# A change to a kernel

A Trainium2 kernel in Tile for eight cores. Each change is traced through the code before it is run; then its result is given, and at the end why.

## The inputs

From the reference program:

~~~python
kernel_name = 'mk_macaron_d1_jaxref_r8_a7ddfe'
_drawn_inputs = setup_float32
def setup_float32(seed: int=0):
    np.random.seed(seed)
    _w = jnp.asarray
    def _L0_attn_setup():
        import jax, jax.numpy as jnp
        import numpy as np
        H = 32
        DN = 128
        DR = 64
        DV = 128
        DQ = DN + DR
        HID = 512
        NEG_INF = -1e+30
        key = jax.random.key(0)
        k0, k1, k2, k3 = jax.random.split(key, 4)
        B, S = (4, 128)
        hidden_states = jax.random.normal(k0, (B, S, HID), dtype=jnp.float32)
        wq = jax.random.normal(k1, (HID, H * DQ), dtype=jnp.float32) * 0.02
        wkv = jax.random.normal(k2, (HID, H * (DN + DV) + DR), dtype=jnp.float32) * 0.02
        wo = jax.random.normal(k3, (H * DV, HID), dtype=jnp.float32) * 0.02
        return {'hidden_states': hidden_states, 'wq': wq, 'wkv': wkv, 'wo': wo}
    _L0_attn_in = _L0_attn_setup()
    def _L0_ffn_setup():
        import jax, jax.numpy as jnp
        import numpy as np
        BATCH, SEQ, D = (2, 256, 512)
        K, TOPK, RANK = (64, 16, 16)
        ALPHA = 32.0
        SCALING = ALPHA / RANK
        key = jax.random.key(0)
        k1, k2, k3, k4 = jax.random.split(key, 4)
        x = jax.random.normal(k1, (BATCH, SEQ, D), dtype=jnp.float32)
        A = jax.random.normal(k2, (K, RANK, D), dtype=jnp.float32) * 0.02
        B = jax.random.normal(k3, (K, D, RANK), dtype=jnp.float32) * 0.02
        Wr = jax.random.normal(k4, (K, D), dtype=jnp.float32) * 0.02
        return {'x': x, 'A': A, 'B': B, 'Wr': Wr}
    _L0_ffn_in = _L0_ffn_setup()
    _d = {'L0_attn_hidden_states': _L0_attn_in['hidden_states'], 'L0_attn_wq': _L0_attn_in['wq'], 'L0_attn_wkv': _L0_attn_in['wkv'], 'L0_attn_wo': _L0_attn_in['wo'], 'L0_ffn_A': _L0_ffn_in['A'], 'L0_ffn_B': _L0_ffn_in['B'], 'L0_ffn_Wr': _L0_ffn_in['Wr']}
    _x0 = _d['L0_attn_hidden_states']
    _d['L0_attn_hidden_states'] = jax.random.normal(jax.random.fold_in(jax.random.key(0), 1), (4, 256, 512), dtype=_x0.dtype)
    del _x0
    return _d
def setup_float32(seed=0):
    import zlib
    import numpy as np
    out = dict(_drawn_inputs(seed))
    spreads = {}
    factors = {'L0_attn_wq': 4.189, 'L0_ffn_A': 2.73, 'L0_ffn_Wr': 2.896}
    for name, (base, spread) in spreads.items():
        noise = np.random.default_rng([zlib.crc32(name.encode()), seed]).standard_normal(out[name].shape)
        drawn = base * np.exp(spread * noise) if base else spread * noise
        out[name] = jnp.asarray(drawn.astype(out[name].dtype))
    for name, factor in factors.items():
        out[name] = (out[name] * factor).astype(out[name].dtype)
    return out
def setup_inputs():
    return {k: jnp.asarray(v).astype(jnp.bfloat16) for k, v in setup_float32(0).items()}
~~~

## The kernel

This version passes the check below.

~~~python
from concourse import mybir, bass
from concourse.libnrt import PhysicalAddress, get_dma_mask_from_physical, logical_to_physical_core_id
BF = mybir.dt.bfloat16
F32 = mybir.dt.float32
AF = mybir.ActivationFunctionType
ALU = mybir.AluOpType
ENG = mybir.EngineType
NEG = -3.0e38
BIG = 1.0e30
H = 16
def input_shard_spec():
    return {
        "L0_attn_hidden_states": (("core_a", "core_b"), "hbm", None),
        "L0_attn_wq": (None, "hbm"),
        "L0_attn_wo": ("hbm", None),
    }
def _phys(arm, rank):
    return logical_to_physical_core_id(arm.logical - arm.logical % 8 + rank, arm.node_id_4, trn_type="TRN2")
def _peer(arm, rank):
    ph = _phys(arm, rank)
    return PhysicalAddress.from_phys(ph, node_id=arm.node_id_4), get_dma_mask_from_physical(arm.pa.phys, ph)
def _engines_to(arm, src, dst):
    return bin(get_dma_mask_from_physical(_phys(arm, src), _phys(arm, dst))).count("1")
def kernel(tc, ins, outs):
    nc = tc.nc
    out = outs[0]
    x_d = ins["L0_attn_hidden_states"]
    wq_d = ins["L0_attn_wq"]
    wkv_d = ins["L0_attn_wkv"]
    wo_d = ins["L0_attn_wo"]
    a_d = ins["L0_ffn_A"]
    b_d = ins["L0_ffn_B"]
    wr_d = ins["L0_ffn_Wr"]
    with tc.sbuf_pool(name="const", bufs=1) as cp, tc.sbuf_pool(name="work", bufs=3) as wp, tc.psum_pool(name="ps", bufs=1) as pa:
        x_sb = cp.tile([128, 512], BF, name="x_sb")
        x1 = cp.tile([128, 512], F32, name="x1")
        x2 = cp.tile([128, 512], F32, name="x2")
        a_sb = cp.tile([128, 8, 512], BF, name="a_sb")
        at = cp.tile([128, 8, 4, 128], BF, name="at")
        b_raw = cp.tile([128, 256, 16], BF, name="b_raw")
        b2 = cp.tile([128, 8, 512], BF, name="b2")
        wr_sb = cp.tile([64, 512], BF, name="wr_sb")
        wrT = cp.tile([128, 4, 64], BF, name="wrT")
        wq = cp.tile([128, 4, H, 192], BF, name="wq")
        wk = cp.tile([128, 4, H * 128], BF, name="wk")
        wv = cp.tile([128, 4, H * 128], BF, name="wv")
        wo = cp.tile([128, H, 512], BF, name="wo")
        ident = cp.tile([128, 128], BF, name="ident")
        mask = cp.tile([128, 384], F32, name="mask")
        epst = cp.tile([128, 1], F32, name="epst")
        xnT = cp.tile([128, 2, 4, 128], BF, name="xnT")
        attnT = cp.tile([128, H, 256], BF, name="attnT")
        part = cp.tile([128, 512], BF, name="part")
        recv = cp.tile([128, 512], BF, name="recv")
        gath = cp.tile([128, 2, 8, 256], BF, name="gath")
        nc.sync.dma_start(out=x_sb[:], in_=x_d.rearrange("o t d -> (o t) d"))
        nc.scalar.dma_start(out=wr_sb[:], in_=wr_d[:, :])
        a_v = a_d.rearrange("k (rh rr) d -> rh k rr d", rh=2)
        for rh in range(2):
            nc.sync.dma_start(out=a_sb[64 * rh:64 * rh + 64], in_=a_v[rh])
        b_v = b_d.rearrange("k (dh d) r -> dh k (d r)", dh=2)
        for dh in range(2):
            nc.sync.dma_start(out=b_raw[64 * dh:64 * dh + 64].rearrange("p d r -> p (d r)"), in_=b_v[dh])
        par_sp = nc.sync.snap(nc.sync.partition_id() % 2)
        par_act = nc.scalar.snap(nc.scalar.partition_id() % 2)
        par_dve = nc.vector.snap(nc.vector.partition_id() % 2)
        wq_v = wq_d.rearrange("(c p) (h e) -> p c h e", p=128, e=192)
        wkv_v = wkv_d.rearrange("(c p) e -> p c e", p=128)
        wo_v = wo_d.rearrange("(h p) e -> p h e", p=128)
        for g in range(4):
            hs = slice(4 * g, 4 * g + 4)
            nc.sync.dma_start(out=wq[:, :, hs, :], in_=wq_v[:, :, hs, :])
            nc.sync.dma_start(out=wk[:, :, 512 * g:512 * g + 512], in_=wkv_v[:, :, bass.ds(par_sp * 2048 + 512 * g, 512)])
            nc.sync.dma_start(out=wv[:, :, 512 * g:512 * g + 512], in_=wkv_v[:, :, bass.ds(par_sp * 2048 + (4096 + 512 * g), 512)])
            nc.sync.dma_start(out=wo[:, hs, :], in_=wo_v[:, hs, :])
        nc.gpsimd.memset(ident[:], 0.0)
        nc.gpsimd.affine_select(out=ident[:], in_=ident[:], compare_op=ALU.not_equal, fill=1.0, base=0,
                                pattern=[[-1, 128]], channel_multiplier=1)
        nc.vector.memset(epst[:], 1e-5)
        nc.scalar.preload_act_table_set("natural_log_exp_and_others")
        nc.gpsimd.memset(gath[:], 0.0)
        nc.gpsimd.memset(mask[:], 0.0)
        for o in (0, 256):
            nc.gpsimd.affine_select(out=mask[:, o:o + 128], in_=mask[:, o:o + 128], compare_op=ALU.is_ge, fill=BIG,
                                    base=0, pattern=[[-1, 128]], channel_multiplier=1)
        def layernorm(dst, src):
            st = wp.tile([128, 6], F32, name="ln_st")
            mv = wp.tile([128, 2], F32, name="ln_mv")
            rs = wp.tile([128, 1], F32, name="ln_rs")
            nc.vector.bn_stats(st[:], src)
            nc.vector.bn_aggr(mv[:], st[:])
            nc.scalar.activation(rs[:], mv[:, 1:2], AF.Ln, bias=epst[:])
            nc.scalar.activation(rs[:], rs[:], AF.Exp, scale=-0.5)
            nc.vector.tensor_scalar(dst, src, mv[:, 0:1], rs[:], op0=ALU.subtract, op1=ALU.mult)
        def transpose_tok(dst, src, copy):
            ps = pa.tile([128, 4, 128], BF, name="ps_x", tag="tr")
            for c in range(4):
                nc.tensor.transpose(ps[:, c, :], src[:, 128 * c:128 * c + 128], ident[:])
            copy(dst, ps[:])
        def route(x_in):
            xn = wp.tile([128, 512], BF, name="xn")
            xt = wp.tile([128, 4, 128], BF, name="xt")
            layernorm(xn[:], x_in)
            transpose_tok(xt[:], xn, nc.vector.tensor_copy)
            pss = pa.tile([128, 64], F32, name="ps_sc", tag="sc", bufs=2)
            for c in range(4):
                nc.tensor.matmul(pss[:], xt[:, c, :], wrT[:, c, :], start=c == 0, stop=c == 3)
            m1 = wp.tile([128, 8], F32, name="m1")
            m2 = wp.tile([128, 8], F32, name="m2")
            s1 = wp.tile([128, 64], F32, name="s1")
            s2 = wp.tile([128, 64], F32, name="s2")
            nm = wp.tile([128, 1], F32, name="nm")
            e = wp.tile([128, 64], F32, name="e")
            g = wp.tile([128, 2, 64], BF, name="g")
            sm = wp.tile([128, 1], F32, name="sm")
            rs = wp.tile([128, 1], F32, name="rs")
            nc.vector.max(m1[:], pss[:])
            nc.vector.tensor_scalar(nm[:], m1[:, 0:1], -1.0, None, op0=ALU.mult)
            nc.vector.match_replace(s1[:], m1[:], pss[:], NEG)
            nc.scalar.activation(e[:], pss[:], AF.Exp, bias=nm[:])
            nc.vector.max(m2[:], s1[:])
            nc.vector.match_replace(s2[:], m2[:], s1[:], NEG)
            nc.vector.scalar_tensor_tensor(g[:, 0, :], s2[:], NEG, e[:], op0=ALU.is_le, op1=ALU.mult, accum_out=sm[:])
            nc.vector.tensor_copy(g[:, 1, :], g[:, 0, :])
            nc.vector.reciprocal(rs[:], sm[:])
            return xt, g, rs
        def gates_T(g):
            psg = pa.tile([128, 128], BF, name="ps_g", tag="acc")
            nc.tensor.transpose(psg[:], g[:].rearrange("p a b -> p (a b)"), ident[:])
            gt = wp.tile([128, 128], BF, name="gt")
            nc.scalar.copy(gt[:], psg[:])
            return gt
        def hidden(xt, gt):
            hg = wp.tile([128, 8, 128], BF, name="hg")
            for q in range(2):
                psh = pa.tile([128, 4, 128], F32, name="ps_h", tag="mm", bufs=2)
                for r in range(4):
                    for c in range(4):
                        nc.tensor.matmul(psh[:, r, :], at[:, 4 * q + r, c, :], xt[:, c, :], start=c == 0, stop=c == 3)
                nc.vector.tensor_tensor(hg[:, 4 * q:4 * q + 4, :], psh[:], gt[:, None, :].broadcast_to([128, 4, 128]), op=ALU.mult)
            return hg
        with tc.collective(replica_groups=[list(range(8))], shared_outs=[xnT[:], recv[:], gath[:]], sems=4) as cc:
            ps = pa.tile([128, 4, 64], BF, name="ps_wr", tag="tr")
            for c in range(4):
                nc.tensor.transpose(ps[:, c, :], wr_sb[:, 128 * c:128 * c + 128], ident[0:64, 0:64])
            nc.vector.tensor_copy(wrT[:], ps[:])
            xt, g, rs = route(x_sb[:])
            for r in range(0, 8, 2):
                ps = pa.tile([128, 2, 4, 128], BF, name="ps_a", tag=("tr", "acc")[r // 2 % 2])
                for rr in range(2):
                    for c in range(4):
                        nc.tensor.transpose(ps[:, rr, c, :], a_sb[:, r + rr, 128 * c:128 * c + 128], ident[:])
                (nc.vector.tensor_copy if r % 4 else nc.scalar.copy)(at[:, r:r + 2], ps[:])
            gt = gates_T(g)
            hg = hidden(xt, gt)
            for r in range(0, 8, 2):
                for dh in range(2):
                    psb = pa.tile([128, 2, 256], F32, name="ps_b", tag=("mm", "sc")[dh], bufs=2)
                    dp = slice(64 * dh, 64 * dh + 64)
                    for rr in range(2):
                        for rh in range(2):
                            nc.tensor.matmul(psb[64 * rh:64 * rh + 64, rr, :], ident[dp, dp], b_raw[dp, :, 8 * rh + r + rr],
                                             start=True, stop=True)
                    (nc.vector.tensor_copy if dh else nc.scalar.copy)(b2[:, r:r + 2, 256 * dh:256 * dh + 256], psb[:])
            pso = pa.tile([128, 512], F32, name="ps_o", tag="mm", bufs=2)
            for r in range(8):
                nc.tensor.matmul(pso[:], hg[:, r, :], b2[:, r, :], start=r == 0, stop=r == 7)
            nc.vector.scalar_tensor_tensor(x1[:], pso[:], rs[:], x_sb[:], op0=ALU.mult, op1=ALU.add)
            xn = wp.tile([128, 512], BF, name="xn")
            layernorm(xn[:], x1[:])
            transpose_tok(xnT[:, bass.ds(par_act, 1), :, :], xn, nc.scalar.copy)
            for arm in tc.SwitchCoreId([ENG.Pool], n=512):
                r = arm.logical % 8
                pe, msk = _peer(arm, r ^ 1)
                cc.remote_dma(xnT[:, r & 1], xnT[:, r & 1], remote_sem=cc.sems[0], pid=pe.pnc,
                              routing_id=pe.rid, dma_engine_mask=msk)
            cc.wait_inc(cc.sems[0], 16, acquire=[xnT[:]])
            pswo = pa.tile([128, 2, 512], F32, name="pswo")
            qT, kT, vT, psV, pn_of, pT_of = {}, {}, {}, {}, {}, {}
            def proj_q(p):
                qT[p] = wp.tile([128, 2, 256], BF, name="qT")
                ps = pa.tile([128, 2, 256], F32, name="ps_q", tag="mm", bufs=2)
                for hh in range(2):
                    for c in range(4):
                        nc.tensor.matmul(ps[:, hh, :], wq[:, c, 2 * p + hh, 0:128], xnT[:, :, c, :], start=c == 0, stop=c == 3)
                nc.scalar.activation(qT[p][:], ps[:], AF.Copy, scale=-(192.0 ** -0.5))
            def proj_k(p):
                kT[p] = wp.tile([128, 2, 256], BF, name="kT")
                ps = pa.tile([128, 2, 256], F32, name="ps_k", tag="mm", bufs=2)
                for hh in range(2):
                    h = 2 * p + hh
                    for c in range(4):
                        nc.tensor.matmul(ps[:, hh, :], wk[:, c, 128 * h:128 * h + 128], xnT[:, :, c, :], start=c == 0, stop=c == 3)
                nc.scalar.copy(kT[p][:], ps[:])
            def proj_v(q, t, part_):
                if part_ == 0:
                    vT[q, t] = wp.tile([128, 512], BF, name=f"v{t}", bufs=2)
                    psV[t] = pa.tile([128, 512], F32, name="ps_v", tag="mm", bufs=2)
                for c in (0, 1) if part_ == 0 else (2, 3):
                    nc.tensor.matmul(psV[t][:], xnT[:, t, c, :], wv[:, c, 512 * q:512 * q + 512], start=c == 0, stop=c == 3)
                if part_:
                    nc.scalar.copy(vT[q, t][:], psV[t][:])
            QS = (slice(0, 128), slice(128, 384))
            def scores(h):
                p, hh = divmod(h, 2)
                pss = pa.tile([128, 384], F32, name="ps_s", tag="sc", bufs=2)
                nc.tensor.matmul(pss[:, 0:128], qT[p][:, hh, 0:128], kT[p][:, hh, 0:128], start=True, stop=True)
                nc.tensor.matmul(pss[:, 128:384], qT[p][:, hh, 128:256], kT[p][:, hh, :], start=True, stop=True)
                mn = wp.tile([128, 2], F32, name="mn")
                su = wp.tile([128, 2], F32, name="su")
                ri = wp.tile([128, 2], F32, name="ri")
                pr = wp.tile([128, 384], BF, name="pr")
                pn = pn_of[h] = wp.tile([128, 384], BF, name="pn")
                for qi, sl in enumerate(QS):
                    nc.vector.tensor_tensor_reduce(pss[:, sl], pss[:, sl], mask[:, sl], 1.0, 3.0e38,
                                                   op0=ALU.add, op1=ALU.min, accum_out=mn[:, qi:qi + 1])
                for qi, sl in enumerate(QS):
                    nc.scalar.activation(pr[:, sl], pss[:, sl], AF.Exp, bias=mn[:, qi:qi + 1], scale=-1.0,
                                         accum_out=su[:, qi:qi + 1])
                nc.vector.reciprocal(ri[:], su[:])
                for qi, sl in enumerate(QS):
                    nc.vector.tensor_scalar(pn[:, sl], pr[:, sl], ri[:, qi:qi + 1], None, op0=ALU.mult)
            def transp(h):
                pst = pa.tile([128, 384], BF, name="ps_t", tag="tr")
                for b in range(3):
                    nc.tensor.transpose(pst[:, 128 * b:128 * b + 128], pn_of[h][:, 128 * b:128 * b + 128], ident[:])
                pT_of[h] = wp.tile([128, 384], BF, name="pT")
                nc.vector.tensor_copy(pT_of[h][:], pst[:])
            def pv(h):
                q, hv = h // 4, (h % 4) * 128
                psa = pa.tile([128, 256], F32, name="ps_at", tag="acc")
                nc.tensor.matmul(psa[:], vT[q, 0][:, hv:hv + 128], pT_of[h][:, 0:256], start=True, stop=False)
                nc.tensor.matmul(psa[:, 128:256], vT[q, 1][:, hv:hv + 128], pT_of[h][:, 256:384], start=False, stop=True)
                nc.vector.tensor_copy(attnT[:, h, :], psa[:])
            def wo_mm(h):
                for t in range(2):
                    nc.tensor.matmul(pswo[:, t, :], attnT[:, h, 128 * t:128 * t + 128], wo[:, h, :], start=h == 0, stop=h == H - 1)
            with tc.manual_schedule(engines={ENG.PE}):
                proj_q(0)
                proj_k(0)
                scores(0)
                proj_v(0, 0, 0)
                proj_v(0, 0, 1)
                scores(1)
                proj_v(0, 1, 0)
                proj_v(0, 1, 1)
                proj_q(1)
                proj_k(1)
                for i in range(H):
                    if i + 2 < H:
                        scores(i + 2)
                    transp(i)
                    p = i // 2 + 2
                    if p < H // 2:
                        (proj_k if i % 2 else proj_q)(p)
                    pv(i)
                    if i // 4 < 3:
                        proj_v(i // 4 + 1, i % 4 // 2, i % 2)
                    if i:
                        wo_mm(i - 1)
                wo_mm(H - 1)
            own = wp.tile([128, 512], F32, name="own")
            nc.scalar.copy(part[:], pswo[:, bass.ds(1 - par_act, 1), :])
            nc.vector.tensor_tensor(own[:], x1[:], pswo[:, bass.ds(par_dve, 1), :], op=ALU.add)
            for arm in tc.SwitchCoreId([ENG.Pool], n=512):
                pe, msk = _peer(arm, arm.logical % 8 ^ 1)
                cc.remote_dma(recv[:], part[:], remote_sem=cc.sems[1], pid=pe.pnc, routing_id=pe.rid, dma_engine_mask=msk)
            cc.wait_inc(cc.sems[1], 16, acquire=[recv[:]])
            nc.vector.tensor_tensor(x2[:], own[:], recv[:], op=ALU.add)
            xt, g, rs = route(x2[:])
            gt = gates_T(g)
            hg = hidden(xt, gt)
            out_v = out.rearrange("b (t p) d -> p (b t) d", p=128)
            for hf in range(2):
                cs = slice(256 * hf, 256 * hf + 256)
                pso = pa.tile([128, 256], F32, name="ps_o", tag="mm", bufs=2)
                for r in range(8):
                    nc.tensor.matmul(pso[:], hg[:, r, :], b2[:, r, cs], start=r == 0, stop=r == 7)
                nc.vector.scalar_tensor_tensor(gath[:, hf, 0, :], pso[:], rs[:], x2[:, cs], op0=ALU.mult, op1=ALU.add)
            for hf in range(2):
                for arm in tc.SwitchCoreId([ENG.Pool], n=512):
                    r = arm.logical % 8
                    if r:
                        pe, msk = _peer(arm, 0)
                        cc.remote_dma(gath[:, hf, r, :], gath[:, hf, 0, :], remote_sem=cc.sems[2 + hf], pid=pe.pnc,
                                      routing_id=pe.rid, dma_engine_mask=msk)
                    else:
                        cc.wait_inc(cc.sems[2 + hf], sum(_engines_to(arm, q, 0) for q in range(1, 8)), acquire=[gath[:, hf]])
            for hf in range(2):
                nc.sync.dma_start(out=out_v[:, :, 256 * hf:256 * hf + 256], in_=gath[:, hf])
~~~

## The check

Each version is built for the chip and then run in the instruction-level simulator with its race detector on. The run must end, and the outputs must be finite and agree with the reference within bounds. A version can fail by a data race, a semaphore race, a deadlock, NaN or inf, wrong values, a read of memory that it has not written, or a refusal by the build. The simulator fills memory that was never written with NaN and refuses most reads of bytes that still belong to an earlier tile. Tile gives a tile its slot at its first write; tiles of one tag take their slots in the order in which the code first writes them, while other ready work may be reordered; a deadlock over slots is found when the kernel is built.

## Change 1, to the kernel above

~~~diff
--- before.py
+++ after.py
@@ -10,9 +10,11 @@
 H = 16
 def input_shard_spec():
     return {
-        "L0_attn_hidden_states": (("core_a", "core_b"), "hbm", None),
+        "L0_attn_hidden_states": (("core_a", "core_b"), None, None),
         "L0_attn_wq": (None, "hbm"),
         "L0_attn_wo": ("hbm", None),
+        "L0_ffn_A": (None, "hbm", None),
+        "L0_ffn_B": (None, None, "hbm"),
     }
 def _phys(arm, rank):
     return logical_to_physical_core_id(arm.logical - arm.logical % 8 + rank, arm.node_id_4, trn_type="TRN2")
@@ -31,14 +33,15 @@
     a_d = ins["L0_ffn_A"]
     b_d = ins["L0_ffn_B"]
     wr_d = ins["L0_ffn_Wr"]
+    NB = 512 * 8 - 4
     with tc.sbuf_pool(name="const", bufs=1) as cp, tc.sbuf_pool(name="work", bufs=3) as wp, tc.psum_pool(name="ps", bufs=1) as pa:
-        x_sb = cp.tile([128, 512], BF, name="x_sb")
-        x1 = cp.tile([128, 512], F32, name="x1")
+        x_sb = cp.tile([128, 2, 512], BF, name="x_sb")
+        xo = cp.tile([128, 2, 512], F32, name="xo")
+        x1 = cp.tile([128, 2, 512], F32, name="x1")
         x2 = cp.tile([128, 512], F32, name="x2")
-        a_sb = cp.tile([128, 8, 512], BF, name="a_sb")
-        at = cp.tile([128, 8, 4, 128], BF, name="at")
-        b_raw = cp.tile([128, 256, 16], BF, name="b_raw")
-        b2 = cp.tile([128, 8, 512], BF, name="b2")
+        a_sb = cp.tile([128, 4, 512], BF, name="a_sb")
+        at = [cp.tile([128, 4, 4, 128], BF, name=f"at{i}") for i in range(2)]
+        bt = [cp.tile([128, 512 * 8], BF, name=f"bt{i}") for i in range(2)]
         wr_sb = cp.tile([64, 512], BF, name="wr_sb")
         wrT = cp.tile([128, 4, 64], BF, name="wrT")
         wq = cp.tile([128, 4, H, 192], BF, name="wq")
@@ -48,41 +51,43 @@
         ident = cp.tile([128, 128], BF, name="ident")
         mask = cp.tile([128, 384], F32, name="mask")
         epst = cp.tile([128, 1], F32, name="epst")
+        scr = cp.tile([1, 1], BF, name="scr")
         xnT = cp.tile([128, 2, 4, 128], BF, name="xnT")
-        attnT = cp.tile([128, H, 256], BF, name="attnT")
+        attnT = [cp.tile([128, 256], BF, name=f"attnT{h}") for h in range(H)]
+        part1 = [cp.tile([128, 512], BF, name=f"part1_{i}") for i in range(2)]
+        recv1 = [cp.tile([128, 512], BF, name=f"recv1_{i}") for i in range(2)]
         part = cp.tile([128, 512], BF, name="part")
         recv = cp.tile([128, 512], BF, name="recv")
         gath = cp.tile([128, 2, 8, 256], BF, name="gath")
-        nc.sync.dma_start(out=x_sb[:], in_=x_d.rearrange("o t d -> (o t) d"))
+        x_v = x_d.rearrange("o (t p) d -> p (o t) d", p=128)
+        nc.sync.dma_start(out=x_sb[:, 0], in_=x_v[:, 0])
+        nc.scalar.dma_start(out=x_sb[:, 1], in_=x_v[:, 1])
         nc.scalar.dma_start(out=wr_sb[:], in_=wr_d[:, :])
         a_v = a_d.rearrange("k (rh rr) d -> rh k rr d", rh=2)
         for rh in range(2):
             nc.sync.dma_start(out=a_sb[64 * rh:64 * rh + 64], in_=a_v[rh])
-        b_v = b_d.rearrange("k (dh d) r -> dh k (d r)", dh=2)
-        for dh in range(2):
-            nc.sync.dma_start(out=b_raw[64 * dh:64 * dh + 64].rearrange("p d r -> p (d r)"), in_=b_v[dh])
+        b_v = b_d.rearrange("k d r -> k (d r)")
+        for rh in range(2):
+            nc.sync.dma_start(out=bt[0][64 * rh:64 * rh + 64, 0:NB], in_=b_v[:, 4 * rh:4 * rh + NB])
         par_sp = nc.sync.snap(nc.sync.partition_id() % 2)
-        par_act = nc.scalar.snap(nc.scalar.partition_id() % 2)
+        par_pe = nc.tensor.snap(nc.tensor.partition_id() % 2)
         par_dve = nc.vector.snap(nc.vector.partition_id() % 2)
         wq_v = wq_d.rearrange("(c p) (h e) -> p c h e", p=128, e=192)
         wkv_v = wkv_d.rearrange("(c p) e -> p c e", p=128)
         wo_v = wo_d.rearrange("(h p) e -> p h e", p=128)
-        for g in range(4):
+        def load(g, what):
             hs = slice(4 * g, 4 * g + 4)
-            nc.sync.dma_start(out=wq[:, :, hs, :], in_=wq_v[:, :, hs, :])
-            nc.sync.dma_start(out=wk[:, :, 512 * g:512 * g + 512], in_=wkv_v[:, :, bass.ds(par_sp * 2048 + 512 * g, 512)])
-            nc.sync.dma_start(out=wv[:, :, 512 * g:512 * g + 512], in_=wkv_v[:, :, bass.ds(par_sp * 2048 + (4096 + 512 * g), 512)])
-            nc.sync.dma_start(out=wo[:, hs, :], in_=wo_v[:, hs, :])
-        nc.gpsimd.memset(ident[:], 0.0)
-        nc.gpsimd.affine_select(out=ident[:], in_=ident[:], compare_op=ALU.not_equal, fill=1.0, base=0,
-                                pattern=[[-1, 128]], channel_multiplier=1)
-        nc.vector.memset(epst[:], 1e-5)
-        nc.scalar.preload_act_table_set("natural_log_exp_and_others")
-        nc.gpsimd.memset(gath[:], 0.0)
-        nc.gpsimd.memset(mask[:], 0.0)
-        for o in (0, 256):
-            nc.gpsimd.affine_select(out=mask[:, o:o + 128], in_=mask[:, o:o + 128], compare_op=ALU.is_ge, fill=BIG,
-                                    base=0, pattern=[[-1, 128]], channel_multiplier=1)
+            cs = slice(512 * g, 512 * g + 512)
+            if what == "v":
+                nc.sync.dma_start(out=wv[:, :, cs], in_=wkv_v[:, :, bass.ds(par_sp * 2048 + (4096 + 512 * g), 512)])
+            elif what == "q":
+                nc.sync.dma_start(out=wq[:, :, hs, :], in_=wq_v[:, :, hs, :])
+            elif what == "k":
+                nc.sync.dma_start(out=wk[:, :, cs], in_=wkv_v[:, :, bass.ds(par_sp * 2048 + 512 * g, 512)])
+            else:
+                nc.sync.dma_start(out=wo[:, hs, :], in_=wo_v[:, hs, :])
+        for what in "vqk":
+            load(0, what)
         def layernorm(dst, src):
             st = wp.tile([128, 6], F32, name="ln_st")
             mv = wp.tile([128, 2], F32, name="ln_mv")
@@ -92,19 +97,12 @@
             nc.scalar.activation(rs[:], mv[:, 1:2], AF.Ln, bias=epst[:])
             nc.scalar.activation(rs[:], rs[:], AF.Exp, scale=-0.5)
             nc.vector.tensor_scalar(dst, src, mv[:, 0:1], rs[:], op0=ALU.subtract, op1=ALU.mult)
-        def transpose_tok(dst, src, copy):
-            ps = pa.tile([128, 4, 128], BF, name="ps_x", tag="tr")
+        def transpose_tok(dst, src, copy, tag="tr"):
+            ps = pa.tile([128, 4, 128], BF, name="ps_x", tag=tag)
             for c in range(4):
                 nc.tensor.transpose(ps[:, c, :], src[:, 128 * c:128 * c + 128], ident[:])
             copy(dst, ps[:])
-        def route(x_in):
-            xn = wp.tile([128, 512], BF, name="xn")
-            xt = wp.tile([128, 4, 128], BF, name="xt")
-            layernorm(xn[:], x_in)
-            transpose_tok(xt[:], xn, nc.vector.tensor_copy)
-            pss = pa.tile([128, 64], F32, name="ps_sc", tag="sc", bufs=2)
-            for c in range(4):
-                nc.tensor.matmul(pss[:], xt[:, c, :], wrT[:, c, :], start=c == 0, stop=c == 3)
+        def topk(pss):
             m1 = wp.tile([128, 8], F32, name="m1")
             m2 = wp.tile([128, 8], F32, name="m2")
             s1 = wp.tile([128, 64], F32, name="s1")
@@ -114,68 +112,97 @@
             g = wp.tile([128, 2, 64], BF, name="g")
             sm = wp.tile([128, 1], F32, name="sm")
             rs = wp.tile([128, 1], F32, name="rs")
-            nc.vector.max(m1[:], pss[:])
+            nc.vector.max(m1[:], pss)
             nc.vector.tensor_scalar(nm[:], m1[:, 0:1], -1.0, None, op0=ALU.mult)
-            nc.vector.match_replace(s1[:], m1[:], pss[:], NEG)
-            nc.scalar.activation(e[:], pss[:], AF.Exp, bias=nm[:])
+            nc.vector.match_replace(s1[:], m1[:], pss, NEG)
+            nc.scalar.activation(e[:], pss, AF.Exp, bias=nm[:])
             nc.vector.max(m2[:], s1[:])
             nc.vector.match_replace(s2[:], m2[:], s1[:], NEG)
             nc.vector.scalar_tensor_tensor(g[:, 0, :], s2[:], NEG, e[:], op0=ALU.is_le, op1=ALU.mult, accum_out=sm[:])
             nc.vector.tensor_copy(g[:, 1, :], g[:, 0, :])
             nc.vector.reciprocal(rs[:], sm[:])
-            return xt, g, rs
-        def gates_T(g):
-            psg = pa.tile([128, 128], BF, name="ps_g", tag="acc")
-            nc.tensor.transpose(psg[:], g[:].rearrange("p a b -> p (a b)"), ident[:])
-            gt = wp.tile([128, 128], BF, name="gt")
-            nc.scalar.copy(gt[:], psg[:])
-            return gt
-        def hidden(xt, gt):
-            hg = wp.tile([128, 8, 128], BF, name="hg")
-            for q in range(2):
-                psh = pa.tile([128, 4, 128], F32, name="ps_h", tag="mm", bufs=2)
-                for r in range(4):
-                    for c in range(4):
-                        nc.tensor.matmul(psh[:, r, :], at[:, 4 * q + r, c, :], xt[:, c, :], start=c == 0, stop=c == 3)
-                nc.vector.tensor_tensor(hg[:, 4 * q:4 * q + 4, :], psh[:], gt[:, None, :].broadcast_to([128, 4, 128]), op=ALU.mult)
-            return hg
-        with tc.collective(replica_groups=[list(range(8))], shared_outs=[xnT[:], recv[:], gath[:]], sems=4) as cc:
-            ps = pa.tile([128, 4, 64], BF, name="ps_wr", tag="tr")
+            return g, rs
+        def router(xt):
+            pss = pa.tile([128, 64], F32, name="ps_sc", tag="sc", bufs=2)
+            for c in range(4):
+                nc.tensor.matmul(pss[:], xt[c], wrT[:, c, :], start=c == 0, stop=c == 3)
+            return pss
+        nc.vector.memset(gath[:], 0.0)
+        shared = [recv1[0][:], recv1[1][:], recv[:], gath[:], at[1][:], bt[1][:]]
+        with tc.manual_schedule(engines={ENG.PE, ENG.Pool}), \
+                tc.collective(replica_groups=[list(range(8))], shared_outs=shared, sems=6) as cc:
+            def to_peer(pairs, sem):
+                for arm in tc.SwitchCoreId([ENG.Pool], n=512):
+                    pe, msk = _peer(arm, arm.logical % 8 ^ 1)
+                    for dst, src in pairs:
+                        cc.remote_dma(dst, src, remote_sem=cc.sems[sem], pid=pe.pnc, routing_id=pe.rid, dma_engine_mask=msk)
+                cc.wait_inc(cc.sems[sem], 16 * len(pairs), acquire=[dst for dst, _ in pairs])
+            nc.gpsimd.memset(ident[:], 0.0)
+            nc.gpsimd.affine_select(out=ident[:], in_=ident[:], compare_op=ALU.not_equal, fill=1.0, base=0,
+                                    pattern=[[-1, 128]], channel_multiplier=1)
+            nc.vector.memset(epst[:], 1e-5)
+            nc.scalar.preload_act_table_set("natural_log_exp_and_others")
+            nc.gpsimd.memset(mask[:], 0.0)
+            for o in (0, 256):
+                nc.gpsimd.affine_select(out=mask[:, o:o + 128], in_=mask[:, o:o + 128], compare_op=ALU.is_ge, fill=BIG,
+                                        base=0, pattern=[[-1, 128]], channel_multiplier=1)
+            xt = wp.tile([128, 4, 256], BF, name="xt1", bufs=1)
+            xns = []
+            for t in range(2):
+                xn = wp.tile([128, 512], BF, name="xn")
+                layernorm(xn[:], x_sb[:, t])
+                xns.append(xn)
+            ps = pa.tile([128, 4, 64], BF, name="ps_wr", tag="mm", bufs=2)
             for c in range(4):
                 nc.tensor.transpose(ps[:, c, :], wr_sb[:, 128 * c:128 * c + 128], ident[0:64, 0:64])
-            nc.vector.tensor_copy(wrT[:], ps[:])
-            xt, g, rs = route(x_sb[:])
-            for r in range(0, 8, 2):
+            nc.scalar.copy(wrT[:], ps[:])
+            for t in range(2):
+                transpose_tok(xt[:, :, 128 * t:128 * t + 128], xns[t], nc.scalar.copy, ("tr", "acc")[t])
+            pss = [router([xt[:, c, 128 * t:128 * t + 128] for c in range(4)]) for t in range(2)]
+            grs = [topk(p[:]) for p in pss]
+            for r in range(0, 4, 2):
                 ps = pa.tile([128, 2, 4, 128], BF, name="ps_a", tag=("tr", "acc")[r // 2 % 2])
                 for rr in range(2):
                     for c in range(4):
                         nc.tensor.transpose(ps[:, rr, c, :], a_sb[:, r + rr, 128 * c:128 * c + 128], ident[:])
-                (nc.vector.tensor_copy if r % 4 else nc.scalar.copy)(at[:, r:r + 2], ps[:])
-            gt = gates_T(g)
-            hg = hidden(xt, gt)
-            for r in range(0, 8, 2):
-                for dh in range(2):
-                    psb = pa.tile([128, 2, 256], F32, name="ps_b", tag=("mm", "sc")[dh], bufs=2)
-                    dp = slice(64 * dh, 64 * dh + 64)
-                    for rr in range(2):
-                        for rh in range(2):
-                            nc.tensor.matmul(psb[64 * rh:64 * rh + 64, rr, :], ident[dp, dp], b_raw[dp, :, 8 * rh + r + rr],
-                                             start=True, stop=True)
-                    (nc.vector.tensor_copy if dh else nc.scalar.copy)(b2[:, r:r + 2, 256 * dh:256 * dh + 256], psb[:])
-            pso = pa.tile([128, 512], F32, name="ps_o", tag="mm", bufs=2)
-            for r in range(8):
-                nc.tensor.matmul(pso[:], hg[:, r, :], b2[:, r, :], start=r == 0, stop=r == 7)
-            nc.vector.scalar_tensor_tensor(x1[:], pso[:], rs[:], x_sb[:], op0=ALU.mult, op1=ALU.add)
-            xn = wp.tile([128, 512], BF, name="xn")
-            layernorm(xn[:], x1[:])
-            transpose_tok(xnT[:, bass.ds(par_act, 1), :, :], xn, nc.scalar.copy)
-            for arm in tc.SwitchCoreId([ENG.Pool], n=512):
-                r = arm.logical % 8
-                pe, msk = _peer(arm, r ^ 1)
-                cc.remote_dma(xnT[:, r & 1], xnT[:, r & 1], remote_sem=cc.sems[0], pid=pe.pnc,
-                              routing_id=pe.rid, dma_engine_mask=msk)
-            cc.wait_inc(cc.sems[0], 16, acquire=[xnT[:]])
-            pswo = pa.tile([128, 2, 512], F32, name="pswo")
+                nc.scalar.copy(at[0][:, r:r + 2], ps[:])
+            psh = []
+            for q in range(2):
+                psh.append(pa.tile([128, 2, 256], F32, name="ps_h", tag="mm", bufs=2))
+                for r in range(2):
+                    for c in range(4):
+                        nc.tensor.matmul(psh[q][:, r, :], at[0][:, 2 * q + r, c, :], xt[:, c, :], start=c == 0, stop=c == 3)
+            psg = pa.tile([128, 256], BF, name="ps_g", tag="tr")
+            gt = wp.tile([128, 256], BF, name="gt1", bufs=1)
+            for t in range(2):
+                nc.tensor.transpose(psg[:, 128 * t:128 * t + 128], grs[t][0][:].rearrange("p a b -> p (a b)"), ident[:])
+            nc.scalar.copy(gt[:], psg[:])
+            hg = wp.tile([128, 4, 256], BF, name="hg1", bufs=1)
+            for q in range(2):
+                nc.vector.tensor_tensor(hg[:, 2 * q:2 * q + 2, :], psh[q][:], gt[:, None, :].broadcast_to([128, 2, 256]), op=ALU.mult)
+            b_r = [bt[i][:].rearrange("p (d r) -> p r d", r=8) for i in range(2)]
+            for t in range(2):
+                pso = pa.tile([128, 512], F32, name="ps_o", tag="sc", bufs=2)
+                for r in range(4):
+                    nc.tensor.matmul(pso[:], hg[:, r, 128 * t:128 * t + 128], b_r[0][:, r, :], start=r == 0, stop=r == 3)
+                rs = grs[t][1]
+                nc.scalar.activation(part1[t][:], pso[:], AF.Copy, scale=rs[:])
+                nc.vector.scalar_tensor_tensor(xo[:, t], pso[:], rs[:], x_sb[:, t], op0=ALU.mult, op1=ALU.add)
+                to_peer([(recv1[t][:], part1[t][:])], t)
+            nc.gpsimd.memset(wo[0:1, 0, 0:1], 0.0)
+            load(0, "o")
+            for g in range(1, 4):
+                for what in "qkvo":
+                    load(g, what)
+            for t in range(2):
+                nc.vector.tensor_tensor(x1[:, t], xo[:, t], recv1[t][:], op=ALU.add)
+                xn = wp.tile([128, 512], BF, name="xn")
+                layernorm(xn[:], x1[:, t])
+                transpose_tok(xnT[:, t], xn, nc.scalar.copy, ("tr", "acc")[t])
+            nc.gpsimd.tensor_copy(scr[:], wo[0:1, H - 1, 0:1])
+            to_peer([(at[1][:], at[0][:]), (bt[1][:, 0:NB], bt[0][:, 0:NB])], 2)
+            ps_peer = pa.tile([128, 512], F32, name="ps_peer")
+            ps_own = pa.tile([128, 512], F32, name="ps_own")
             qT, kT, vT, psV, pn_of, pT_of = {}, {}, {}, {}, {}, {}
             def proj_q(p):
                 qT[p] = wp.tile([128, 2, 256], BF, name="qT")
@@ -231,60 +258,82 @@
                 psa = pa.tile([128, 256], F32, name="ps_at", tag="acc")
                 nc.tensor.matmul(psa[:], vT[q, 0][:, hv:hv + 128], pT_of[h][:, 0:256], start=True, stop=False)
                 nc.tensor.matmul(psa[:, 128:256], vT[q, 1][:, hv:hv + 128], pT_of[h][:, 256:384], start=False, stop=True)
-                nc.vector.tensor_copy(attnT[:, h, :], psa[:])
-            def wo_mm(h):
-                for t in range(2):
-                    nc.tensor.matmul(pswo[:, t, :], attnT[:, h, 128 * t:128 * t + 128], wo[:, h, :], start=h == 0, stop=h == H - 1)
-            with tc.manual_schedule(engines={ENG.PE}):
-                proj_q(0)
-                proj_k(0)
-                scores(0)
-                proj_v(0, 0, 0)
-                proj_v(0, 0, 1)
-                scores(1)
-                proj_v(0, 1, 0)
-                proj_v(0, 1, 1)
-                proj_q(1)
-                proj_k(1)
-                for i in range(H):
-                    if i + 2 < H:
-                        scores(i + 2)
-                    transp(i)
-                    p = i // 2 + 2
-                    if p < H // 2:
-                        (proj_k if i % 2 else proj_q)(p)
-                    pv(i)
-                    if i // 4 < 3:
-                        proj_v(i // 4 + 1, i % 4 // 2, i % 2)
-                    if i:
-                        wo_mm(i - 1)
-                wo_mm(H - 1)
-            own = wp.tile([128, 512], F32, name="own")
-            nc.scalar.copy(part[:], pswo[:, bass.ds(1 - par_act, 1), :])
-            nc.vector.tensor_tensor(own[:], x1[:], pswo[:, bass.ds(par_dve, 1), :], op=ALU.add)
-            for arm in tc.SwitchCoreId([ENG.Pool], n=512):
-                pe, msk = _peer(arm, arm.logical % 8 ^ 1)
-                cc.remote_dma(recv[:], part[:], remote_sem=cc.sems[1], pid=pe.pnc, routing_id=pe.rid, dma_engine_mask=msk)
-            cc.wait_inc(cc.sems[1], 16, acquire=[recv[:]])
-            nc.vector.tensor_tensor(x2[:], own[:], recv[:], op=ALU.add)
-            xt, g, rs = route(x2[:])
-            gt = gates_T(g)
-            hg = hidden(xt, gt)
+                nc.vector.tensor_copy(attnT[h][:], psa[:])
+            def wo_peer(h):
+                nc.tensor.matmul(ps_peer[:], attnT[h][:, bass.ds(par_pe * -128 + 128, 128)], wo[:, h, :], start=h == 0, stop=h == H - 1)
+            def wo_own(h):
+                nc.tensor.matmul(ps_own[:], attnT[h][:, bass.ds(par_pe * 128, 128)], wo[:, h, :], start=h == 0, stop=False)
+            LATE = 8
+            proj_v(0, 0, 0)
+            proj_v(0, 0, 1)
+            proj_q(0)
+            proj_k(0)
+            scores(0)
+            proj_v(0, 1, 0)
+            proj_v(0, 1, 1)
+            scores(1)
+            proj_q(1)
+            proj_k(1)
+            for i in range(H):
+                if i + 2 < H:
+                    scores(i + 2)
+                transp(i)
+                p = i // 2 + 2
+                if p < H // 2:
+                    (proj_k if i % 2 else proj_q)(p)
+                elif i >= H - 4:
+                    wo_own(LATE + i - (H - 4))
+                pv(i)
+                if i // 4 < 3:
+                    proj_v(i // 4 + 1, i % 4 // 2, i % 2)
+                if i:
+                    wo_peer(i - 1)
+                    if i - 1 < LATE:
+                        wo_own(i - 1)
+            wo_peer(H - 1)
+            nc.scalar.copy(part[:, 0:256], ps_peer[:, 0:256])
+            nc.vector.tensor_copy(part[:, 256:512], ps_peer[:, 256:512])
+            to_peer([(recv[:], part[:])], 3)
+            for h in range(LATE + 4, H):
+                wo_own(h)
+            nc.tensor.matmul(ps_own[:], ident[:], recv[:], start=False, stop=True)
+            nc.vector.tensor_tensor(x2[:], ps_own[:], x1[:, bass.ds(par_dve, 1), :].rearrange("p o d -> p (o d)"), op=ALU.add)
+            xn = wp.tile([128, 512], BF, name="xn")
+            xt = wp.tile([128, 4, 128], BF, name="xt2", bufs=1)
+            layernorm(xn[:], x2[:])
+            transpose_tok(xt[:], xn, nc.vector.tensor_copy)
+            pss = router([xt[:, c, :] for c in range(4)])
+            g, rs = topk(pss[:])
+            hs = wp.tile([128, 8, 128], BF, name="hs", bufs=1)
+            for q in range(2):
+                psh = pa.tile([128, 4, 128], F32, name="ps_h2", tag="mm", bufs=2)
+                for r in range(4):
+                    for c in range(4):
+                        nc.tensor.matmul(psh[:, r, :], at[q][:, r, c, :], xt[:, c, :], start=c == 0, stop=c == 3)
+                nc.scalar.copy(hs[:, 4 * q:4 * q + 4], psh[:])
+            psg = pa.tile([128, 128], BF, name="ps_g2", tag="acc")
+            gt = wp.tile([128, 128], BF, name="gt2", bufs=1)
+            nc.tensor.transpose(psg[:], g[:].rearrange("p a b -> p (a b)"), ident[:])
+            nc.vector.tensor_copy(gt[:], psg[:])
+            hg = wp.tile([128, 8, 128], BF, name="hg2", bufs=1)
+            for q in range(4):
+                nc.vector.tensor_tensor(hg[:, 2 * q:2 * q + 2, :], hs[:, 2 * q:2 * q + 2, :],
+                                        gt[:, None, :].broadcast_to([128, 2, 128]), op=ALU.mult)
             out_v = out.rearrange("b (t p) d -> p (b t) d", p=128)
             for hf in range(2):
                 cs = slice(256 * hf, 256 * hf + 256)
-                pso = pa.tile([128, 256], F32, name="ps_o", tag="mm", bufs=2)
+                pso = pa.tile([128, 256], F32, name="ps_o2", tag="mm", bufs=2)
                 for r in range(8):
-                    nc.tensor.matmul(pso[:], hg[:, r, :], b2[:, r, cs], start=r == 0, stop=r == 7)
+                    nc.tensor.matmul(pso[:], hg[:, r, :], b_r[r // 4][:, r % 4, cs], start=r == 0, stop=r == 7)
                 nc.vector.scalar_tensor_tensor(gath[:, hf, 0, :], pso[:], rs[:], x2[:, cs], op0=ALU.mult, op1=ALU.add)
             for hf in range(2):
                 for arm in tc.SwitchCoreId([ENG.Pool], n=512):
                     r = arm.logical % 8
                     if r:
                         pe, msk = _peer(arm, 0)
-                        cc.remote_dma(gath[:, hf, r, :], gath[:, hf, 0, :], remote_sem=cc.sems[2 + hf], pid=pe.pnc,
+                        cc.remote_dma(gath[:, hf, r, :], gath[:, hf, 0, :], remote_sem=cc.sems[4 + hf], pid=pe.pnc,
                                       routing_id=pe.rid, dma_engine_mask=msk)
                     else:
-                        cc.wait_inc(cc.sems[2 + hf], sum(_engines_to(arm, q, 0) for q in range(1, 8)), acquire=[gath[:, hf]])
+                        cc.wait_inc(cc.sems[4 + hf], sum(_engines_to(arm, q, 0) for q in range(1, 8)), acquire=[gath[:, hf]])
             for hf in range(2):
                 nc.sync.dma_start(out=out_v[:, :, 256 * hf:256 * hf + 256], in_=gath[:, hf])
~~~

### Trace

1. Hunks in order.
   - Input spec: `L0_attn_hidden_states` loses its pair split (256 tokens per core). A splits on rank (8 of 16), B on its last axis (local `[64, 512, 8]`).
   - Tiles: `x_sb`, `x1` and new `xo` hold two token tiles. `a_sb` halves, `at` becomes two 4 KiB tiles, and `bt` two 8 KiB tiles replace `b_raw`/`b2`. `attnT` becomes 16 tiles; `part1`, `recv1` and `scr` are new.
   - Loads: `bt[0]` gets NB = 4092 elements per row; `load(g, what)`; `par_pe` replaces `par_act`.
   - Constants move inside the collective, PE and Pool are both manually scheduled, sems become 6, and `to_peer` is new.
   - FFN 1: both tiles on both cores with half the ranks; partial sums exchanged on sems 0 and 1.
   - `wo[0:1,0,0:1]` memset, `scr` copy, and weight exchange on sem 2.
   - `wo_peer`/`wo_own` replace `wo_mm`; `ps_peer` and `ps_own` replace `pswo`; `recv` uses sem 3.
   - FFN 2: `at[q]`, `hs`, `b_r[r // 4]`; the gather uses sems 4 and 5.

2. A and B indices. `a_v` with rh=2 on 8 local ranks gives rr=4, so partition 64·rh+k, slot rr holds A[k, 4rh+rr]. `in_=b_v[:, 4 * rh:4 * rh + NB]` puts source element 4rh+j at column j, so column 8d+r on half rh is B[k, d, 4rh+r]. Partition meaning matches. For rh=1 the source ends at 4+4092=4096, the row's exact end.

   Is column 4092..4095, never written, ever read? `b_r` is used with r from 0 to 3; the last column is 8·511+3=4091. The peer copy sends `0:NB` too. Not read.

3. FFN 1. `x_v` is `[128, 2, 512]`; the two loads fill both tiles. `xt[:, c, :]` is 256 wide, and each `psh` is 2·256·4=2048 bytes, one bank. The r=0 group ends before r=1 starts, so a bit clear in the shared bank meets only a finished sum. `psh[0]` and `psh[1]` live together on "mm" with two slots; `ps_wr` was evacuated by `nc.scalar.copy(wrT[:], ps[:])` first.

   `pso` sums own ranks; `part1[t]` = pso·rs, `xo` = pso·rs+x, and `x1` = `xo` + `recv1`. Both cores run the same router on the same x, so gates and `rs` match. The halves add to the old sum, with one bf16 rounding of the received half. `scale=rs[:]` is a `[128,1]` operand, which the Trainium skill's ScalarE page lists as a scale form.

   ACT and DVE both read the bank of `pso`. Can they collide? Tile's bank tracker serializes two engines on one bank of one tensor; this also covers `ps_peer`, read in halves by both.

4. Slots on the manual PE order. "tr": `ps_x`, `ps_a`(r=0), `psg`, `ps_x`, `ps_t`...; "acc": `ps_x`, `ps_a`(r=2), `ps_x`, `ps_at`...; "sc": two router banks, two `pso`, then scores. Each successor waits on copies or top-k reads that need only earlier PE work: `topk` needs the router matmuls alone, and the g transposes come before `pso`. Banks: 1+1+2+2+1+1=8, full but not over.

   Work tags: `xn` has three buffers and at most two live; `rs` and `g` are allocated three times in all. SBUF is about 139 KiB const plus roughly 33 KiB work, well under 208 KiB.

5. Exchanges on sems 0 and 1. Each Pool issues `remote_dma(recv1[t], part1[t])` and then waits 16. Is 16 right? The pair count was 16 for `xnT` on the same peer and mask function. Both Pools send before waiting, so neither starves the other. `recv1`, `at[1]` and `bt[1]` have no local writer and are in `shared_outs`, and their readers follow the `acquire`. `gath` is cleared by DVE before the collective opens.

6. Sem 2: two DMAs on one semaphore, `16 * len(pairs)` = 32. The Trainium skill's DMA page warns that a partial count on a shared semaphore can be met by a later DMA's increments. Here the only wait is for 32, the total of both, so it can pass only when both have landed. `at[0]` and `bt[0]` are never rewritten, so the outgoing reads have no later writer. Receive side: PE reads `at[1]` only in `at[q][:, r, c, :]`, after the acquire.

7. Pool and SP pacing. `nc.gpsimd.memset(wo[0:1, 0, 0:1], 0.0)` precedes `load(0, "o")`, which overwrites it: a tracked write after write. `scr` reads `wo[0:1, 15, 0]`, written by the g=3 "o" load.

   Could Pool and SP form a cycle? The first wo load waits for Pool past sem 1; that exchange needs x, A, B, Wr and `bt[0]`, all loaded earlier in the text. The later copy waits on SP loads that need nothing further from Pool. No cycle. PE reaching late heads waits on SP for its weights. `scr` is `[1, 1]` on both sides, an ordinary SBUF copy.

8. Heads. `proj_v(0, 0, *)` moves ahead of `proj_q(0)`; all read `xnT`, written statically for t=0 and 1. i=0: no wo. i=1: `wo_peer(0)` and `wo_own(0)`, both start=True. i=8: h=7 to both. i=9: `wo_peer(8)` only. i=12: p=8 is not below 8, so `wo_own(8)`; i=15: `wo_own(11)`. The tail does 12..15. Own coverage is 0..15 once each; peer is 0..14 in the loop plus 15.

   `attnT[11]` was copied out after `pv(11)` at i=11, before `wo_own(11)` at i=15. The last own matmul adds `ident.T @ recv`, stop=True, with start=False onto the bits that h=0 set. `ps_own` and `ps_peer` are separate banks, so neither start clears the other.

9. Register slices. `par_pe * -128 + 128` is 128 for parity 0 and 0 for parity 1; plus 128 stays within 256. `par_pe * 128` is the complement. Each core's own tile is thus tile parity, matching `x1[:, bass.ds(par_dve, 1), :]` and the gather order r = 2b+t.

   Is a register offset on the stationary operand accepted? The Trainium skill does not say that it is forbidden; the partition range is static and the element step is 1. A builder objection to the negative factor cannot be read from the printed lines. This remains a residual risk.

10. Exchange 3: `part` is wholly written by two half copies and sent, and PE then waits for `recv` in the identity matmul. Only `ps_peer` feeds `part`, so the peers do not wait on each other's `ps_own`. The order holds without a cycle.

11. FFN 2. `hs[:, 4q+r]` pairs `at[q]` slot r, and `b_r[r // 4][:, r % 4, cs]` pairs the same core's ranks. Own half plus peer half covers 16 ranks; addition order differs harmlessly. `hs` is fully written before the four `hg` multiplies. `psh` and `pso` on "mm" alternate two slots, freed by ACT and then DVE. The gather uses `cc.sems[4 + hf]` with the highest index 5 of 6, and its expected sum still comes from `_engines_to`.

12. Numerics. New roundings are `part1` in bf16 and `hs` in bf16 before gating. The two cores' `x1` differ by a bf16 rounding of a partial FFN output, feeding different heads only. This is the same order as the existing bf16 `part`; near-tied second routing choices are a small exposure.

13. Weighing: no race, missing write, slot cycle or index fault follows from the lines. The riskiest new access is the read of `bt[1]` through `b_r`, closed by the last column 4091 and by the wait for 32. What remains open is builder acceptance of the PE register slice, and small rounding. The forecast is that the version passes.

Verdict before the run: it passes the check (chance of passing: 77 in 100).

### Result

The version passed the check.

## Why change 1 passed

A near version failed with a data race:

~~~text
concourse.bass_interp.WorkerRaceCondition: Worker process crashed during simulation: 1 (exit code 1)
Worker 1 raised bass_rust.RaceCondition: Multi-core race on gath_145: prior op issued by core 0, current op issued by core 2 (detected on core 0)
WRITE(gath_145) without proper synchronization with prior op WRITE(gath_145) which is core 0 Pool instruction #12, but this WRITE is only synchronized with core 0 Pool instructions through #4.
Prior Instruction I-1365 :  PL Memset out=[dt.bfloat16@gath_145_set:[[4096, 128], [1, 4096]]] mode=Const constant=0  update:S[Pool_88]++1 layer=timed_kernel
[cut]
~~~

From that version to this one:

~~~diff
--- before.py
+++ after.py
@@ -128,4 +128,5 @@
                 nc.tensor.matmul(pss[:], xt[c], wrT[:, c, :], start=c == 0, stop=c == 3)
             return pss
+        nc.vector.memset(gath[:], 0.0)
         shared = [recv1[0][:], recv1[1][:], recv[:], gath[:], at[1][:], bt[1][:]]
         with tc.manual_schedule(engines={ENG.PE, ENG.Pool}), \
@@ -194,5 +195,4 @@
                 for what in "qkvo":
                     load(g, what)
-            nc.gpsimd.memset(gath[:], 0.0)
             for t in range(2):
                 nc.vector.tensor_tensor(x1[:, t], xo[:, t], recv1[t][:], op=ALU.add)
~~~

The easiest place to break was the zeroing of `gath`. Core 2 writes `gath[:, hf, r, :]` in core 0's memory, and core 0 zeroes all 4096 elements per partition itself. Core 0's later instructions need not be known to core 2: every `to_peer` goes to `arm.logical % 8 ^ 1`, so cores 0 and 1 exchange, and cores 2 and 3. Nothing printed tells core 2, before its gather send, how far core 0 has got inside the collective.

What keeps it right is `nc.vector.memset(gath[:], 0.0)` placed before `tc.collective(...)`, whose `shared` list contains `gath[:]`. In the near version the memset stood on Pool after the wo loads. Its message names exactly that pair: core 0's Memset, Pool instruction #12, against a write issued by core 2 that is synchronized with core 0's Pool only through #4. That opening the collective supplies the earlier ordering is likely, inferred from the message and the two passing placements.

The move changes both place and engine. The kernel before change 1 passed with `nc.gpsimd.memset(gath[:], 0.0)` before the collective, so place decides. The other new sends go between paired cores into `recv1`, `recv`, `at[1]` and `bt[1]`, which have no local writer, and their readers are held by `acquire`.

On a chip. No chip run of this version is shown, and a pass in the simulator leaves that open.

The trace in hindsight. Step 5 holds the deciding fact, "`gath` is cleared by DVE before the collective opens", but does not say why core 2 needs it; step 13 ranks `bt[1]` as riskiest instead.

False: step 5, "Each Pool issues ... and then waits 16" and "Both Pools send before waiting": `cc.wait_inc` by default holds no engine; here accesses to the acquired buffers wait. Step 7, "waits for Pool past sem 1": the memset of `wo` follows the sends in Pool order, not the arrival of the count. Step 12, "feeding different heads only": `x1` also enters `x2` as the residual.

Step 9's doubt about the PE register slice is settled for build and simulator, and step 12's rounding doubt for these inputs.

To carry over. When a change moves the local initialization of a buffer that non-partner cores write remotely, check that it stands before the collective that lists the buffer in `shared_outs`; exchanges between pairs do not order it for the other cores.
